# A change to a kernel

A Trainium2 kernel in raw Bass. Each change is traced through the code before it is run; then its result is given, and at the end why.

## The inputs

From the reference program:

~~~python
kernel_name = 'mk_vit_tower_postln_d1_tok_img768_r4_e30c38'
~~~

The reference program's inputs, by name, type and shape:

~~~text
x: float32 [16, 3, 96, 96]
L0_tok_W_emb: float32 [768, 192]
L0_tok_b_emb: float32 [192]
L0_tok_pos_embedding: float32 [1, 37, 192]
L0_tok_cls_token: float32 [1, 1, 192]
L0_attn_Wq: float32 [12, 192, 16]
L0_attn_Wk: float32 [12, 192, 16]
L0_attn_Wv: float32 [12, 192, 16]
L0_attn_bq: float32 [12, 16]
L0_attn_bk: float32 [12, 16]
L0_attn_bv: float32 [12, 16]
L0_attn_Wo: float32 [192, 192]
L0_attn_bo: float32 [192]
L0_ffn_Wr: float32 [192, 8]
L0_ffn_br: float32 [8]
L0_ffn_Wgu: float32 [8, 192, 384]
L0_ffn_bgu: float32 [8, 384]
L0_ffn_Wd: float32 [8, 192, 192]
L0_ffn_bd: float32 [8, 192]
~~~

## The kernel

This version passes the check below. Parts that the changes do not touch are left out, as marked.

~~~python
import math
from contextlib import ExitStack
import concourse.bass as bass
from concourse import mybir
F32 = mybir.dt.float32
F32R = mybir.dt.float32r
BF16 = mybir.dt.bfloat16
U32 = mybir.dt.uint32
ALU = mybir.AluOpType
ACT = mybir.ActivationFunctionType
AX_X = mybir.AxisListType.X
P = 128
IMAGES, SEQ, D = 16, 37, 192
TOKENS = IMAGES * SEQ
HALF = TOKENS // 2
DB = D - P
PATCH_DIM = 768
CHUNKS = PATCH_DIM // P
HEADS, HD = 12, 16
PAIRS, MEMBERS = IMAGES // 2, 2
QG = 3
QH = HEADS // QG
VG = 4
VH = HEADS // VG
VW = 64
PAIR_TOKENS = MEMBERS * SEQ
SCORES = HEADS * SEQ
KEYS = VH * SEQ
EXPERTS, INNER = 8, 192
FT = EXPERTS * INNER // P
TILES = 5
PADDED = TILES * P
LAST = TOKENS - (TILES - 1) * P
PARTS = [(0, 2), (2, 5)]
X_RING = 4
WE_GROUPS = ((0, 1), (1, 2), (2, 4), (4, 6))
KEYS_ON_ACT = 2
LOTS = 6
TL = FT // LOTS
LOT_GU = TL * P
LOT = 4 * LOT_GU + TL * D
PIECES = 2 * LOTS
PIECE = LOT // 2
STAGES = 4
ATT_SCALE = 0.25
ALPHA, LIMIT, EPS = 1.702, 7.0, 1e-5
SILU_LIMIT = ALPHA * LIMIT / (1.0 + math.exp(-ALPHA * LIMIT))
MASKED = -1e37
_COLS = [("pos_a", SEQ), ("pos_b", SEQ), ("bemb_a", 1), ("bemb_b", 1), ("cls_a", 1), ("cls_b", 1),
         ("bq", QG), ("bk", QG), ("bv", 2), ("bg", FT), ("bu", FT), ("br", EXPERTS),
         ("wr_a", EXPERTS), ("wr_b", EXPERTS), ("head_mask", QH), ("value_mask", VH * HD),
         ("causal", SEQ), ("ident", P), ("bd", D)]
COL = {}
_at = 0
# ... lines 55 to 57 left out
SMALL = _at
def part_range(part):
    a, b = PARTS[part]
    return a * P, min(b * P, TOKENS) - a * P
def build_program(nc, x_t, w_emb, small, w_qk, w_v, w_o, sel, w_experts, out):
    with ExitStack() as ctx:
        def sb(stack, name, shape, dt=F32):
            return stack.enter_context(nc.sbuf_tensor(name, shape, dt))
        def sem(name):
            return ctx.enter_context(nc.semaphore(name))
# ... lines 68 to 74 left out
        wr_sb = sb(ctx, "wr_sb", [P, 2, 2, EXPERTS], F32R)
        bd_sb = sb(ctx, "bd_sb", [P, 2, D], F32R)
        bd_hi, bd_lo = bd_sb[:, 0], bd_sb[:, 1]
        res_a = sb(ctx, "res_a", [P, PADDED])
        res_b = sb(ctx, "res_b", [P, PADDED])
        wo_sb = sb(ctx, "wo_sb", [P, 2, D])
        h1 = sb(ctx, "h1", [P, TILES, D])
        h1_ahi = sb(ctx, "h1_ahi", [P, PADDED], F32R)
        h1_alo = sb(ctx, "h1_alo", [P, PADDED], F32R)
# ... lines 84 to 96 left out
        route = sb(ctx, "route", [P, TILES, EXPERTS])
        route_st = sb(ctx, "route_st", [P, PADDED], F32R)
        sel_sb = sb(ctx, "sel_sb", [P, FT * P], F32R)
        warm = sb(ctx, "warm", [P, 1])
# ... lines 101 to 104 left out
        with ExitStack() as early:
# ... lines 106 to 112 left out
            wv_raw = sb(early, "wv_raw", [P, 2, D])
        experts = sb(ctx, "experts", [P, 2, LOTS, LOT], F32R)
        experts_hi, experts_lo = experts[:, 0], experts[:, 1]
        ctx_t = sb(ctx, "ctx_t", [P, 2, PADDED])
        with ExitStack() as att:
            keys = sb(att, "keys", [P, QG, PAIRS, QH, SEQ])
            values = sb(att, "values", [KEYS, MEMBERS, PAIRS, VG, VW])
            queries = sb(att, "queries", [P, QG, PAIRS, PAIR_TOKENS])
            rep = [sb(att, f"rep_{n}", [P, IMAGES, VH, SEQ], F32R) for n in ("ahi", "alo", "bst")]
            wv_hi = sb(att, "wv_hi", [P, 2, D], F32R)
            wv_lo = sb(att, "wv_lo", [P, 2, D], F32R)
            with ExitStack() as proj:
                wqk_hi = sb(proj, "wqk_hi", [P, 2, 2, QG, 3 * DB], F32R)
                wqk_lo = sb(proj, "wqk_lo", [P, 2, 2, QG, 3 * DB], F32R)
                h_ahi = sb(proj, "h_ahi", [P, TOKENS], F32R)
                h_alo = sb(proj, "h_alo", [P, TOKENS], F32R)
                h_bst = sb(proj, "h_bst", [P, TOKENS], F32R)
                key_bias = sb(proj, "key_bias", [P, KEYS_ON_ACT])
            shifted = sb(att, "shifted", [PAIR_TOKENS, 2, SCORES])
            expd = sb(att, "expd", [PAIR_TOKENS, 2, SCORES])
            probs = sb(att, "probs", [PAIR_TOKENS, 2, SCORES])
            probs_t = sb(att, "probs_t", [KEYS, 2, VG, PAIR_TOKENS])
            top_score = sb(att, "top_score", [PAIR_TOKENS, 2, HEADS])
            prob_sum = sb(att, "prob_sum", [PAIR_TOKENS, 2, HEADS])
            prob_inv = sb(att, "prob_inv", [PAIR_TOKENS, 2, HEADS])
        NMAX = part_range(1)[1]
        SPREAD_MORE = 5
        route_w = sb(ctx, "route_w", [EXPERTS, NMAX])
        route_dram = nc.dram_tensor("route_dram", (EXPERTS, NMAX), F32, kind="Internal").ap()
        GU_RING, RING = 7, 7
        up = sb(ctx, "up", [P, GU_RING, NMAX])
        silu = sb(ctx, "silu", [P, RING, NMAX])
        spread = sb(ctx, "spread", [P, RING + SPREAD_MORE, NMAX])
        glu = sb(ctx, "glu", [P, RING, NMAX])
        hid = sb(ctx, "hid", [P, RING, NMAX])
        hid_hi = sb(ctx, "hid_hi", [P, RING, NMAX], F32R)
        hid_lo = sb(ctx, "hid_lo", [P, RING, NMAX], F32R)
        y2 = sb(ctx, "y2", [P, 2, D])
        result = sb(ctx, "result", [P, TILES, D])
        bank = [ctx.enter_context(nc.psum_tensor(f"bank{i}", [P, 512], F32)) for i in range(8)]
        x_in = [sem(f"x_in{c}") for c in range(CHUNKS)]
        we_first_in, we_in, small_in, wqk_in, wv_in, wo_in, sel_in = (
            sem(n) for n in ("we_first_in", "we_in", "small_in", "wqk_in", "wv_in", "wo_in", "sel_in"))
        stage_in = [sem(f"stage_in{i}") for i in range(PIECES)]
        out_done = [sem(f"out_done{i}") for i in range(3)]
        shift2_done, last_done = sem("shift2_done"), sem("last_done")
        shift01_done, first_done = sem("shift01_done"), sem("first_done")
        warm_done = sem("warm_done")
        zeros_done = sem("zeros_done")
        zero_fill, v_zero = sem("zero_fill"), sem("v_zero")
        pool_zero = sem("pool_zero")
        prep_done = sem("prep_done")
        const_done, const_hi_done, const_lo_done, key_bias_done, bu1_done = (
            sem(n) for n in ("const_done", "const_hi_done", "const_lo_done", "key_bias_done", "bu1_done"))
        x_hi_done, x_lo_done = sem("x_hi_done"), sem("x_lo_done")
        we_hi_done, we_rest_done, we_lo_done = sem("we_hi_done"), sem("we_rest_done"), sem("we_lo_done")
        emb_chunk, emb_done = sem("emb_chunk"), sem("emb_done")
        res_b_part, res_done, h_hi_done, h_lo_done = sem("res_b_part"), sem("res_done"), sem("h_hi_done"), sem("h_lo_done")
        wqk_hi_done, wqk_lo_done = sem("wqk_hi_done"), sem("wqk_lo_done")
        qk_ps, q_done, k_done, k_act_done = (sem(n) for n in ("qk_ps", "q_done", "k_done", "k_act_done"))
        rep_done, v_ps, v_done = sem("rep_done"), sem("v_ps"), sem("v_done")
        mask_done = sem("mask_done")
        scores_ps, top_done, shift_done, exp_done = (
            sem(n) for n in ("scores_ps", "top_done", "shift_done", "exp_done"))
        sum_done, inv_done, probs_done = sem("sum_done"), sem("inv_done"), sem("probs_done")
        probs_ps, probs_t_done, ctx_ps, ctx_done = (
            sem(n) for n in ("probs_ps", "probs_t_done", "ctx_ps", "ctx_done"))
        y_ps, stats_done, mv_done, std_done, rstd_done, h1_done = (
            sem(n) for n in ("y_ps", "stats_done", "mv_done", "std_done", "rstd_done", "h1_done"))
        h1t_ps, h1_hi_done, h1_lo_done = sem("h1t_ps"), sem("h1_hi_done"), sem("h1_lo_done")
        logit_ps, router, share_done, route_done = (
            sem(n) for n in ("logit_ps", "router", "share_done", "route_done"))
        route_ps, route_hi_done, route_lo_done = (
            sem(n) for n in ("route_ps", "route_hi_done", "route_lo_done"))
        split_hi, split_done = sem("split_hi"), sem("split_done")
        wv_hi_done, wv_lo_done, sel_done = sem("wv_hi_done"), sem("wv_lo_done"), sem("sel_done")
        spread_ps, gate_ps, up_ps = sem("spread_ps"), sem("gate_ps"), sem("up_ps")
        route_w_done, route_out = sem("route_w_done"), sem("route_out")
        spread_in = [sem(f"spread_in{t}") for t in range(FT)]
        spread_done, up_done, silu_done, bg_done = (
            sem(n) for n in ("spread_done", "up_done", "silu_done", "bg_done"))
        glu_done, hid_done, hid_lo_last = sem("glu_done"), sem("hid_done"), sem("hid_lo_last")
        half_gap_done = sem("half_gap_done")
        hid_hi_done, hid_lo_done, down_ps = sem("hid_hi_done"), sem("hid_lo_done"), sem("down_ps")
        y2_half, y2_done, stats2_done, mv2_done, std2_done, rstd2_done, result_done = (
            sem(n) for n in ("y2_half", "y2_done", "stats2_done", "mv2_done", "std2_done", "rstd2_done", "result_done"))
        def col(name, rows=P):
            a, b = COL[name]
            return sm[0:rows, a:b]
        units = [(part, t) for part in range(2) for t in range(FT)]
        UNITS = len(units)
        SPREAD = (3, 3, ())
        HIDDEN = (4, 4, (14, 17, 20, 24))
        LO = (4, 4, (14, 17, 20, 24))
        DOWN = (7, 7, (12, 14, 17, 19, 21))
        def router_weights():
            return sm[:, COL["wr_a"][0]:COL["wr_b"][1]].rearrange("d (r e) -> d r e", r=2)
        def due(u, step):
            lag, first, sooner = step
            def upto(v):
                return min(UNITS, v + 1 - lag + sum(v >= c for c in sooner)) if v >= first else 0
            return range(upto(u - 1), upto(u))
        LO_ON_DVE = 1
        LAST_STEP = UNITS + DOWN[0] - len(DOWN[2])
        FIRST_PART_DOWN = next(u for u in range(LAST_STEP) if FT - 1 in due(u, DOWN))
        def tiles_down(u):
            return sum(PARTS[part][1] - PARTS[part][0] for part, _ in units[:u + 1])
        def acc(i, half=0):
            rows = LAST if i == TILES - 1 else P
            return bank[DOWN_BANK[i]][0:rows, half * D:(half + 1) * D]
        def expert_weights(t, half):
            at = (t % TL) * P
            return [slice((2 * r + half) * LOT_GU + at, (2 * r + half) * LOT_GU + at + P) for r in range(2)]
        def down_weights(t):
            at = 4 * LOT_GU + (t % TL) * D
            return slice(at, at + D)
        QK_BANK = (5, 6, 7, 4, 0, 1)
        SCORES_BANK, VALUES_BANK, PROBS_BANK, CTX_BANK = (6, 7), (4, 2), 5, 3
        Y_BANK = (0, 1, 7, 5, 3)
        H1T_BANK = ((2, 0), (5, 7))
        ROUTER_BANK = (4, 5)
        GATE_BANK, UP_BANK = (0, 2), (1, 6)
        DOWN_BANK = (4, 7, 5, 4, 3)
        def spread_slot(u):
            part, t = units[u]
            if part == 0:
                return u % RING
            return RING + t if t < SPREAD_MORE else t - SPREAD_MORE
        def owners(t):
            cuts = sorted({t * P, (t + 1) * P} | {c for c in range(0, FT * P, INNER) if t * P < c < (t + 1) * P})
            return [(c0 // INNER, c0 - t * P, c1 - t * P) for c0, c1 in zip(cuts, cuts[1:])]
        SPREAD_BANK = 3
        MASK_FROM = 4
        WARM_UP = 9
        POSITIONS = 16
        def slots(t, half):
            return t.rearrange("d (m p k) -> d p m k", m=MEMBERS, p=PAIRS)[:, 4 * half:4 * half + 4]
        def qk_bank(g, w):
            return bank[QK_BANK[2 * g + 1 - w]][:, 0:HALF].rearrange("d (p k) -> d p k", p=PAIRS)
        def by_pair(t):
            return t.rearrange("d (p m k) -> d p m k", p=PAIRS // 2, m=MEMBERS)
# ... lines 254 to 281 left out
            def store(n, a, b):
                sp.dma_start(out[a * P:b * P, :].rearrange("(i t) d -> t i d", t=P), result[:, a:b, :])\
                    .then_inc(out_done[n], 16)
# ... lines 285 to 293 left out
        def _(pool):
# ... lines 295 to 298 left out
            for n, (a, b) in enumerate(WE_GROUPS):
                if a == 0:
                    pool.wait_ge(we_hi_done, 1)
                else:
                    pool.wait_ge(we_rest_done, n)
                pool.tensor_tensor(we_sb[:, a:b, 2 * P:3 * P], we_raw[:, a:b, 0:P],
# ... lines 305 to 330 left out
            def split_lo(k):
                lot, cols = k // 2, slice(k % 2 * PIECE, (k % 2 + 1) * PIECE)
                pool.wait_ge(split_hi, k + 1)
                pool.tensor_tensor(experts_lo[:, lot, cols], stage[:, k % STAGES, :],
                                   experts_hi[:, lot, cols].bitcast(F32), ALU.subtract).then_inc(split_done, 1)
            split_lo(0)
            split_lo(1)
# ... lines 338 to 353 left out
            def hidden_lo(u):
                n = part_range(units[u][0])[1]
                r = u % RING
                pool.wait_ge(hid_hi_done, u + 1)
                if u >= RING:
                    pool.wait_ge(down_ps, tiles_down(u - RING))
                pool.tensor_tensor(hid_lo[:, r, 0:n], hid[:, r, 0:n], hid_hi[:, r, 0:n].bitcast(F32),
                                   ALU.subtract).then_inc(hid_lo_done, 1)
# ... lines 362 to 366 left out
        def _(act):
            def deviations(*tiles):
                for i in tiles:
                    act.wait_ge(mv_done, i + 1)
                    act.activation(std[:, i:i + 1], mv[:, i, 1:2], ACT.Sqrt, bias=eps[:]).then_inc(std_done, 1)
            def h1_rounded(part):
                c0 = PARTS[part][0] * P
                n = (PARTS[part][1] - PARTS[part][0]) * P
                bank_a, bank_b = H1T_BANK[part]
                act.wait_ge(h1t_ps, 2 * part + 1)
                act.activation(h1_ahi[:, c0:c0 + n], bank[bank_a][:, 0:n], ACT.Copy).then_inc(h1_hi_done, 1)
                act.wait_ge(h1t_ps, 2 * part + 2)
                act.activation(h1_bst[0:DB, c0:c0 + n], bank[bank_b][0:DB, 0:n], ACT.Copy)\
                    .then_inc(h1_hi_done, 1)
            def shares(part):
                a, b = PARTS[part]
                act.wait_ge(router, 6 * part + 5)
                act.activation(half_gap[:, a:b], gap[:, a:b], ACT.Tanh, scale=0.5).then_inc(half_gap_done, 1)
                act.wait_ge(half_gap_done, part + 1)
                for k, sign in ((0, 0.5), (1, -0.5)):
                    act.activation(share[:, k, a:b], half_gap[:, a:b], ACT.Copy, bias=0.5, scale=sign)\
                        .then_inc(share_done, 1)
            def route_rounded(part):
                a, b = PARTS[part]
                act.wait_ge(route_ps, part + 1)
                if part == 1:
                    act.activation(route_w[:], bank[ROUTER_BANK[part]][0:EXPERTS, 0:NMAX], ACT.Copy,
                                   scale=1.0 / ALPHA).then_inc(route_w_done, 1)
                act.activation(route_st[0:EXPERTS, a * P:b * P],
                               bank[ROUTER_BANK[part]][0:EXPERTS, 0:(b - a) * P],
                               ACT.Copy).then_inc(route_hi_done, 1)
# ... lines 398 to 414 left out
            act.activation(wv_hi[:], wv_raw[:], ACT.Copy).then_inc(wv_hi_done, 1)
            act.activation(ident_bf[:], col("ident"), ACT.Copy).then_inc(const_done, 1)
            act.activation(causal_bf[:], col("causal"), ACT.Copy).then_inc(const_done, 1)
            for n in range(4):
                half, res, dst = n % 2, (res_a[:], res_b[0:DB, :])[n // 2], (h_ahi[:], h_bst[0:DB, :])[n // 2]
                cols = slice(half * HALF, (half + 1) * HALF)
                act.wait_ge(res_done, n + 1)
                act.activation(slots(dst, half), by_pair(res[:, cols]), ACT.Copy).then_inc(h_hi_done, 1)
                if n == 1:
                    act.wait_ge(sel_in, 16)
                    act.activation(sel_sb[:], sel_raw[:], ACT.Copy).then_inc(sel_done, 1)
            def split_hi_piece(k):
                lot, cols = k // 2, slice(k % 2 * PIECE, (k % 2 + 1) * PIECE)
                act.wait_ge(stage_in[k], 16)
                act.activation(experts_hi[:, lot, cols], stage[:, k % STAGES, :], ACT.Copy).then_inc(split_hi, 1)
            act.wait_ge(emb_done, 4)
            split_hi_piece(0)
            split_hi_piece(1)
            act.wait_ge(pool_zero, 2)
            for g in range(QG):
# ... lines 435 to 443 left out
                for m in range(MEMBERS):
                    rows = slice(m * DB, (m + 1) * DB)
                    act.activation(queries[rows, g, :, m * SEQ:(m + 1) * SEQ], src[rows], ACT.Identity,
                                   bias=sm[rows, COL["bq"][0] + g:COL["bq"][0] + g + 1]).then_inc(q_done, 1)
            pads = values[:].rearrange("k m p g c -> k (m p g) c")[:, :, VH * HD:VW]
            act.wait_ge(zeros_done, 1)
# ... lines 450 to 491 left out
            def gating(u):
                part, t = units[u]
                n = part_range(part)[1]
                act.wait_ge(gate_ps, u + 1)
                if u == 0:
                    act.wait_ge(bg_done, 1)
                if u >= RING:
                    act.wait_ge(glu_done, u - RING + 1)
                act.activation(silu[:, u % RING, 0:n], bank[GATE_BANK[u % 2]][:, 0:n], ACT.Silu,
                               bias=bg_scaled[:, t:t + 1], scale=ALPHA).then_inc(silu_done, 1)
# ... lines 502 to 505 left out
            def hidden_hi(u):
                n = part_range(units[u][0])[1]
                r = u % RING
                act.wait_ge(hid_done, u + 1)
                if u >= RING:
                    act.wait_ge(down_ps, tiles_down(u - RING))
                act.activation(hid_hi[:, r, 0:n], hid[:, r, 0:n], ACT.Copy).then_inc(hid_hi_done, 1)
            for u in range(LAST_STEP):
                if 1 < u < UNITS:
# ... lines 515 to 549 left out
        def _(dve):
            dve.memset(zeros_bf[:], 0.0).then_inc(zeros_done, 1)
            dve.memset(eps[:], EPS).then_inc(prep_done, 1)
            dve.memset(route_st[:].bitcast(F32), 0.0).then_inc(prep_done, 1)
            dve.memset(res_a[:, TOKENS:PADDED], 0.0).then_inc(prep_done, 1)
            dve.memset(res_b[:], 0.0).then_inc(prep_done, 1)
# ... lines 556 to 567 left out
            for part, rows in (("a", P), ("b", DB)):
                pos, bias, cls = (col(f"{n}_{part}", rows) for n in ("pos", "bemb", "cls"))
                dve.tensor_scalar(pos[:, 1:SEQ], pos[:, 1:SEQ], bias, None, ALU.add).then_inc(prep_done, 1)
                dve.tensor_scalar(pos[:, 0:1], pos[:, 0:1], cls, None, ALU.add).then_inc(prep_done, 1)
            dve.tensor_scalar(key_bias[:], col("head_mask")[:, 0:KEYS_ON_ACT],
                              sm[:, COL["bk"][0] + QG - 1:COL["bk"][0] + QG], None, ALU.mult)\
# ... lines 574 to 581 left out
            def embedded(n):
                half, res, rows, part = n % 2, (res_a[:], res_b[0:DB, :])[n // 2], (P, DB)[n // 2], "ab"[n // 2]
                dve.wait_ge(emb_done, n + 1)
                dve.tensor_tensor(
                    res[:, half * HALF:(half + 1) * HALF].rearrange("d (b k) -> d b k", k=SEQ),
                    bank[n][0:rows, 0:HALF].rearrange("d (b k) -> d b k", k=SEQ),
                    col(f"pos_{part}", rows).unsqueeze(1).broadcast_to([rows, IMAGES // 2, SEQ]),
                    ALU.add).then_inc(res_done if n < 2 else res_b_part, 1)
                if n >= 2:
                    dve.wait_ge(res_b_part, n - 1)
# ... lines 592 to 594 left out
            def rests(n):
                half, res = n % 2, (res_a[:], res_b[0:DB, :])[n // 2]
                hi, lo = ((h_ahi[:], h_alo[:]), (h_bst[0:DB, :], h_bst[DB:P, :]))[n // 2]
                dve.wait_ge(res_done, n + 1)
                dve.wait_ge(h_hi_done, n + 1)
                dve.tensor_tensor(slots(lo, half), by_pair(res[:, half * HALF:(half + 1) * HALF]),
                                  slots(hi.bitcast(F32), half), ALU.subtract).then_inc(h_lo_done, 1)
# ... lines 602 to 615 left out
            def value_rows(p):
                dve.wait_ge(v_ps, p + 1)
                src = bank[VALUES_BANK[p % 2]][0:KEYS, 0:MEMBERS * D].rearrange("k (s c) -> k s c", c=VH * HD)
                keep = col("value_mask", KEYS).unsqueeze(1).broadcast_to([KEYS, MEMBERS * VG, VH * HD])
                dst = values[:, :, p, :, 0:VH * HD]
                dve.tensor_tensor(dst, src.rearrange("k (m g) c -> k m g c", m=MEMBERS),
                                  keep.rearrange("k (m g) c -> k m g c", m=MEMBERS), ALU.mult)\
                    .then_inc(v_done, 1)
            def by_head(t):
                return t.rearrange("q (h k) -> q h k", h=HEADS)
# ... lines 626 to 647 left out
            def norm_stats(i):
                dve.wait_ge(y_ps, i + 1)
                dve.bn_stats(stats[:, i, :], bank[Y_BANK[i]][:, 0:D]).then_inc(stats_done, 1)
                dve.wait_ge(stats_done, i + 1)
                dve.bn_aggr(mv[:, i, :], stats[:, i, :]).then_inc(mv_done, 1)
            def norm_apply(i):
                dve.wait_ge(std_done, i + 1)
                dve.reciprocal(rstd[:, i:i + 1], std[:, i:i + 1]).then_inc(rstd_done, 1)
                dve.wait_ge(rstd_done, i + 1)
                dve.wait_ge(mv_done, i + 1)
                dve.tensor_scalar(h1[:, i, :], bank[Y_BANK[i]][:, 0:D], mv[:, i, 0:1], rstd[:, i:i + 1],
                                  ALU.subtract, ALU.mult).then_inc(h1_done, 1)
            def h1_rests(part):
                c0 = PARTS[part][0] * P
                n = (PARTS[part][1] - PARTS[part][0]) * P
                bank_a, bank_b = H1T_BANK[part]
                dve.wait_ge(h1_hi_done, 2 * part + 1)
                dve.tensor_tensor(h1_alo[:, c0:c0 + n], bank[bank_a][:, 0:n],
                                  h1_ahi[:, c0:c0 + n].bitcast(F32), ALU.subtract).then_inc(h1_lo_done, 1)
                dve.wait_ge(h1_hi_done, 2 * part + 2)
                dve.tensor_tensor(h1_bst[DB:P, c0:c0 + n], bank[bank_b][0:DB, 0:n],
                                  h1_bst[0:DB, c0:c0 + n].bitcast(F32), ALU.subtract).then_inc(h1_lo_done, 1)
# ... lines 670 to 693 left out
            def choose(part, steps=range(5)):
                a, b = PARTS[part]
                n = b - a
                for step in steps:
                    if step == 0:
# ... lines 699 to 704 left out
                        dve.wait_ge(router, 6 * part + 1)
                        dve.tensor_tensor(logits[:, a:b, :], logits[:, a:b, :], both[:, :, 1], ALU.add)\
                            .then_inc(router, 1)
                    if step == 1:
# ... lines 709 to 729 left out
            def share_out(part):
                a, b = PARTS[part]
                n = b - a
                dve.wait_ge(route_done, 3 * part + 1)
                dve.wait_ge(share_done, 2 * part + 2)
                for k in range(2):
                    ins = dve.tensor_tensor(pick[:, k, a:b, :], pick[:, k, a:b, :],
                                            share[:, k, a:b].unsqueeze(2).broadcast_to([P, n, EXPERTS]),
                                            ALU.mult)
                ins.then_inc(route_done, 1)
                dve.wait_ge(route_done, 3 * part + 2)
                dve.tensor_tensor(route[:, a:b, :], pick[:, 0, a:b, :], pick[:, 1, a:b, :], ALU.add)\
                    .then_inc(route_done, 1)
            def route_rests(part):
                a, b = PARTS[part]
                dve.wait_ge(route_hi_done, part + 1)
                dve.tensor_tensor(route_st[32:40, a * P:b * P], bank[ROUTER_BANK[part]][0:EXPERTS, 0:(b - a) * P],
                                  route_st[0:EXPERTS, a * P:b * P].bitcast(F32), ALU.subtract)\
                    .then_inc(route_lo_done, 1)
            def ups(u):
                part, t = units[u]
                if u == 0:
                    dve.wait_ge(bu1_done, 1)
                n = part_range(part)[1]
                dve.wait_ge(up_ps, u + 1)
                if u >= GU_RING:
                    dve.wait_ge(hid_done, u - GU_RING + 1)
                dve.tensor_scalar(up[:, u % GU_RING, 0:n], bank[UP_BANK[u % 2]][:, 0:n], bu1[:, t:t + 1], LIMIT + 1.0,
                                  ALU.add, ALU.min).then_inc(up_done, 1)
            def weighted(u):
                n = part_range(units[u][0])[1]
                r = u % RING
                dve.wait_ge(silu_done, u + 1)
                if u < FT:
                    dve.wait_ge(spread_done, u + 1)
                else:
                    dve.wait_ge(spread_in[u - FT], 16 * len(owners(u - FT)))
                if u >= RING:
                    dve.wait_ge(hid_done, u - RING + 1)
                dve.scalar_tensor_tensor(out=glu[:, r, 0:n], in0=silu[:, r, 0:n], scalar=SILU_LIMIT,
                                         in1=spread[:, spread_slot(u), 0:n], op0=ALU.min, op1=ALU.mult)\
                    .then_inc(glu_done, 1)
            def hidden(u):
                n = part_range(units[u][0])[1]
                r = u % RING
                dve.wait_ge(glu_done, u + 1)
                dve.wait_ge(up_done, u + 1)
                if u >= RING:
                    dve.wait_ge(hid_hi_done, u - RING + 1)
                    dve.wait_ge(hid_lo_done, u - RING + 1)
                dve.scalar_tensor_tensor(out=hid[:, r, 0:n], in0=up[:, u % GU_RING, 0:n], scalar=1.0 - LIMIT,
                                         in1=glu[:, r, 0:n], op0=ALU.max, op1=ALU.mult).then_inc(hid_done, 1)
            def hidden_lo(u):
                n = part_range(units[u][0])[1]
                r = u % RING
                dve.wait_ge(hid_hi_done, u + 1)
                if u >= RING:
                    dve.wait_ge(down_ps, tiles_down(u - RING))
                dve.tensor_tensor(hid_lo[:, r, 0:n], hid[:, r, 0:n], hid_hi[:, r, 0:n].bitcast(F32),
                                  ALU.subtract).then_inc(hid_lo_last, 1)
            def sum_h1(i):
                dve.wait_ge(down_ps, tiles_down(FT - 1))
                dve.tensor_tensor(y2[:, i, :], acc(i), h1[:, i, :], ALU.add).then_inc(y2_half, 1)
                dve.wait_ge(y2_half, i + 1)
                dve.tensor_tensor(y2[:, i, :], y2[:, i, :], acc(i, 1), ALU.add).then_inc(y2_done, 1)
            def before_norm(i):
                return y2[:, i, :] if i < 2 else acc(i)
            def sum_stats(*tiles):
                for i in tiles:
                    rows = LAST if i == TILES - 1 else P
                    if i < 2:
                        dve.wait_ge(y2_done, i + 1)
                    else:
                        dve.wait_ge(down_ps, tiles_down(UNITS - 1) - (TILES - 1 - i))
                    dve.bn_stats(stats[0:rows, i, :], before_norm(i)).then_inc(stats2_done, 1)
                for n, i in enumerate(tiles):
                    rows = LAST if i == TILES - 1 else P
                    dve.wait_ge(stats2_done, tiles[0] + n + 1)
                    dve.bn_aggr(mv[0:rows, i, :], stats[0:rows, i, :]).then_inc(mv2_done, 1)
            def results(lot, tiles):
                a, b = PARTS[lot]
                dve.wait_ge(std2_done, lot + 1)
                dve.reciprocal(rstd[:, a:b], std[:, a:b]).then_inc(rstd2_done, 1)
                dve.wait_ge(rstd2_done, lot + 1)
                if lot == 1:
                    i = TILES - 1
                    dve.scalar_tensor_tensor(out=shift2[0:LAST, :], in0=mv[0:LAST, i, 0:1], scalar=-1.0,
                                             in1=rstd[0:LAST, i:i + 1], op0=ALU.mult, op1=ALU.mult)\
                        .then_inc(shift2_done, 1)
                for i in tiles:
                    rows = LAST if i == TILES - 1 else P
                    dve.tensor_scalar(result[0:rows, i, :], before_norm(i), mv[0:rows, i, 0:1],
                                      rstd[0:rows, i:i + 1], ALU.subtract, ALU.mult).then_inc(result_done, 1)
            norm_stats(2)
            h1_rests(0)
            norm_apply(2)
            norm_stats(3)
            norm_apply(3)
            norm_stats(4)
            choose(0, [0, 1, 2])
            ups(0)
            norm_apply(4)
            choose(0, [3, 4])
            for u in range(LAST_STEP):
                for v in due(u, HIDDEN):
                    if v < UNITS - 1:
                        weighted(v)
                    hidden(v)
                if u == UNITS - 1:
                    weighted(u)
                if 0 < u < UNITS:
                    ups(u)
                if u == 0:
                    share_out(0)
                if u == 2:
                    route_rests(0)
                if u == 4:
                    h1_rests(1)
                if u in (7, 8, 9):
                    choose(1, [(0, 2, 4)[u - 7]])
                for v in due(u, LO):
                    if v >= UNITS - LO_ON_DVE:
                        hidden_lo(v)
                if u in (7, 8):
                    choose(1, [(1, 3)[u - 7]])
                if u == 9:
                    share_out(1)
                if u == 12:
                    route_rests(1)
                if u == FIRST_PART_DOWN:
                    sum_h1(0)
                    sum_h1(1)
                if u == FIRST_PART_DOWN + 2:
                    sum_stats(0, 1)
            dve.wait_ge(std2_done, 1)
            dve.reciprocal(rstd[:, 0:2], std[:, 0:2]).then_inc(rstd2_done, 1)
            dve.wait_ge(rstd2_done, 1)
            dve.scalar_tensor_tensor(out=shift01[:], in0=mv[:, 0:2, 0], scalar=-1.0, in1=rstd[:, 0:2],
                                     op0=ALU.mult, op1=ALU.mult).then_inc(shift01_done, 1)
            sum_stats(2, 3, 4)
            dve.wait_ge(mv2_done, TILES)
            results(1, (2, 3))
        @block.tensor
        def _(pe):
            pe.wait_ge(zeros_done, 1)
            for _ in range(WARM_UP):
                pe.matmul(bank[7][:, :], zeros_bf[:, 0:P], zeros_bf[:], start=True, stop=True)
            a_hi, a_lo, b_both = slice(0, P), slice(2 * P, 3 * P), slice(P, 2 * P)
            HI_TERMS = ((0, a_hi), (1, a_hi), (2, b_both), (3, b_both), (0, a_lo), (1, a_lo))
            LO_TERMS = ((0, a_hi), (1, a_hi), (2, b_both), (3, b_both))
            def embed(b, w, x, c, start, stop):
                half = b % 2
                return pe.matmul(bank[b][:, 0:HALF], we_sb[:, c, w],
                                 x[:, c % X_RING, half * HALF:(half + 1) * HALF], start=start, stop=stop)
            for c in range(CHUNKS - 1):
                pe.wait_ge(we_lo_done, 2 * next(n + 1 for n, (a, b) in enumerate(WE_GROUPS) if a <= c < b))
                pe.wait_ge(x_hi_done, c + 1)
                for b, w in HI_TERMS:
                    embed(b, w, x_hi, c, c == 0 and w is not a_lo, False)
                pe.wait_ge(x_lo_done, c + 1)
                for b, w in LO_TERMS:
                    mm = embed(b, w, x_lo, c, False, False)
                mm.then_inc(emb_chunk, 1)
            pe.wait_ge(we_lo_done, 2 * len(WE_GROUPS))
            pe.wait_ge(x_hi_done, CHUNKS)
            pe.wait_ge(x_lo_done, CHUNKS)
            for out_bank in range(4):
                c = CHUNKS - 1
                for terms, x in ((HI_TERMS, x_hi), (LO_TERMS, x_lo)):
                    for b, w in terms:
                        if b == out_bank:
                            mm = embed(b, w, x, c, False, x is x_lo)
                mm.then_inc(emb_done, 1)
            A_HI, A_LO, B_ALL = ((wqk_hi, 0, h_ahi), (wqk_lo, 0, h_ahi)), ((wqk_hi, 0, h_alo),), \
                ((wqk_hi, 1, h_bst), (wqk_lo, 1, h_bst))
            def query_keys(n, terms):
                g, w = n // 2, 1 - n % 2
                for m in range(MEMBERS):
                    wc = slice(DB - m * DB, DB - m * DB + P)
                    hc = slice(m * HALF, (m + 1) * HALF)
                    for wt, r, h in terms:
                        mm = pe.matmul(bank[QK_BANK[n]][:, 0:HALF], wt[:, w, r, g, wc], h[:, hc],
                                       start=(h is h_ahi and m == 0 and wt is wqk_hi),
                                       stop=(h is h_bst and m == 1 and wt is wqk_lo))
                if h is h_bst:
                    mm.then_inc(qk_ps, 1)
            EARLY = 4
            pe.wait_ge(wqk_lo_done, 2)
# ... lines 918 to 926 left out
            for n in range(2 * QG):
                if n < EARLY:
                    query_keys(n, B_ALL)
                else:
                    query_keys(n, A_HI + A_LO + B_ALL)
            def scores(p):
# ... lines 933 to 937 left out
                if p >= MASK_FROM:
                    pe.wait_ge(mask_done, p - MASK_FROM + 1)
                else:
                    if p >= 2:
                        pe.wait_ge(shift_done, p - 1)
                    pe.matmul(ps[0:PAIR_TOKENS, 0:SCORES].rearrange("q (h k) -> q h k", h=HEADS),
                              ident_bf[0:PAIR_TOKENS, 0:PAIR_TOKENS],
                              causal_bf[0:PAIR_TOKENS, :].unsqueeze(1).broadcast_to([PAIR_TOKENS, HEADS, SEQ]),
                              start=True, stop=False)
                for g in range(QG):
                    mm = pe.matmul(ps[0:PAIR_TOKENS, g * QH * SEQ:(g + 1) * QH * SEQ], queries[:, g, p, :],
                                   keys[:, g, p].rearrange("d h k -> d (h k)"), start=False,
                                   stop=(p >= MASK_FROM or g == QG - 1),
                                   skip_group_check=(p >= MASK_FROM))
                mm.then_inc(scores_ps, 1)
            def pair_values(p):
                if p == 0:
# ... lines 955 to 959 left out
                for m in range(MEMBERS):
                    terms = ((rep[0], wv_hi, 0), (rep[0], wv_lo, 0), (rep[1], wv_hi, 0),
                             (rep[2], wv_hi, 1), (rep[2], wv_lo, 1))
                    for k, (h, wt, r) in enumerate(terms):
                        mm = pe.matmul(bank[VALUES_BANK[p % 2]][0:KEYS, m * D:(m + 1) * D],
                                       h[:, m * PAIRS + p].rearrange("d v k -> d (v k)"), wt[:, r, :],
                                       start=(k == 0), stop=(k == 4))
                mm.then_inc(v_ps, 1)
            def turn(p):
                pe.wait_ge(probs_done, p + 1)
                if p >= 1:
                    pe.wait_ge(probs_t_done, p)
                for g in range(VG):
                    mm = pe.transpose(bank[PROBS_BANK][0:KEYS, g * PAIR_TOKENS:(g + 1) * PAIR_TOKENS],
                                      probs[:, p % 2, g * KEYS:(g + 1) * KEYS],
                                      sm[0:PAIR_TOKENS, COL["ident"][0]:COL["ident"][0] + PAIR_TOKENS])
                mm.then_inc(probs_ps, 1)
            def contexts(p):
                pe.wait_ge(probs_t_done, p + 1)
# ... lines 979 to 983 left out
                for m in range(MEMBERS):
                    for g in range(VG):
                        r0, c0 = VW * (g % 2), (g // 2) * PAIR_TOKENS + m * SEQ
                        mm = pe.matmul(bank[CTX_BANK][r0:r0 + VW, c0:c0 + SEQ], values[:, m, p, g, :],
                                       probs_t[:, p % 2, g, m * SEQ:(m + 1) * SEQ], start=True, stop=True)
                mm.then_inc(ctx_ps, 1)
            ident = col("ident")
            def project(i):
                cols = slice(i * P, (i + 1) * P)
                y = bank[Y_BANK[i]]
                pe.matmul(y[:, 0:D], ctx_t[:, 0, cols], wo_sb[:, 0, :], start=True, stop=False)
                pe.matmul(y[:, 0:D], ctx_t[:, 1, cols], wo_sb[:, 1, :], start=False, stop=False)
                pe.matmul(y[:, 0:P], res_a[:, cols], ident, start=False, stop=False)
                pe.matmul(y[:, P:D], res_b[:, cols], ident[:, 0:DB], start=False, stop=True)\
                    .then_inc(y_ps, 1)
            def turn_h1(part):
                a, b = PARTS[part]
                pe.wait_ge(h1_done, b)
                for r, (c0, c1) in enumerate(((0, P), (P, D))):
                    for i in range(a, b):
                        mm = pe.transpose(bank[H1T_BANK[part][r]][0:c1 - c0, (i - a) * P:(i - a + 1) * P],
                                          h1[:, i, c0:c1], ident)
                    mm.then_inc(h1t_ps, 1)
            def router_logits(part, tiles):
                a, b = PARTS[part]
# ... lines 1009 to 1013 left out
                for i in tiles:
                    cols = slice(i * P, (i + 1) * P)
                    for k, (h, r) in enumerate(((h1_ahi, 0), (h1_alo, 0), (h1_bst, 1))):
                        mm = pe.matmul(bank[ROUTER_BANK[part]][:, (i - a) * 2 * EXPERTS:(i - a + 1) * 2 * EXPERTS],
                                       h[:, cols], wr_sb[:, r].rearrange("d s e -> d (s e)"),
                                       start=(k == 0), stop=(k == 2))
                if tiles[-1] == b - 1:
                    mm.then_inc(logit_ps, 1)
            def gate_up(u):
                part, t = units[u]
                t0, n = part_range(part)
                lot = t // TL
                if t == 0:
                    pe.wait_ge(h1_lo_done, 2 * part + 2)
                if part == 0 and t % TL == 0:
                    pe.wait_ge(split_done, 2 * lot + 2)
                for which, done, used in ((0, gate_ps, silu_done), (1, up_ps, up_done)):
                    if u >= 2:
                        pe.wait_ge(used, u - 1)
                    ps = bank[(GATE_BANK, UP_BANK)[which][u % 2]][:, 0:n]
                    wa, wb = expert_weights(t, which)
                    terms = ((experts_hi, wa, h1_ahi), (experts_lo, wa, h1_ahi), (experts_hi, wa, h1_alo),
                             (experts_hi, wb, h1_bst), (experts_lo, wb, h1_bst))
                    for k, (wt, w, h) in enumerate(terms):
                        mm = pe.matmul(ps, wt[:, lot, w], h[:, t0:t0 + n], start=(k == 0), stop=(k == 4))
                    mm.then_inc(done, 1)
            def routes(part):
                a, b = PARTS[part]
                pe.wait_ge(route_done, 3 * part + 3)
                for i in range(a, b):
                    mm = pe.transpose(bank[ROUTER_BANK[part]][0:EXPERTS, (i - a) * P:(i - a + 1) * P],
                                      route[:, i, :], ident)
                mm.then_inc(route_ps, 1)
            def spreads(u):
                part, t = units[u]
                t0, n = part_range(part)
                if t == 0:
                    pe.wait_ge(route_lo_done, part + 1)
                if u:
                    pe.wait_ge(spread_done, u)
                pe.matmul(bank[SPREAD_BANK][:, 0:n], sel_sb[:, t * P:(t + 1) * P], route_st[:, t0:t0 + n],
                          start=True, stop=True).then_inc(spread_ps, 1)
            def down(u):
                part, t = units[u]
                a, b = PARTS[part]
                if u < UNITS - LO_ON_DVE:
                    pe.wait_ge(hid_lo_done, u + 1)
                else:
                    pe.wait_ge(hid_lo_last, u - (UNITS - LO_ON_DVE) + 1)
                for i in range(a, b):
                    rows = LAST if i == TILES - 1 else P
                    cols = slice((i - a) * P, (i - a) * P + rows)
                    if part == 0:
                        both = bank[DOWN_BANK[i]][:, 0:2 * D]
                        if t == 0:
                            pe.wait_ge(h1_lo_done, 4)
                            pe.matmul(both, route_st[:, i * P:(i + 1) * P], bd_sb[:].rearrange("e s d -> e (s d)"),
                                      start=True, stop=False, skip_group_check=True)
                        pe.matmul(both.rearrange("t (s d) -> t s d", s=2), hid_hi[:, u % RING, cols],
                                  experts[:, :, t // TL, down_weights(t)], start=False, stop=False,
                                  skip_group_check=True)
                        mm = pe.matmul(acc(i), hid_lo[:, u % RING, cols], experts_hi[:, t // TL, down_weights(t)],
                                       start=False, stop=(t == FT - 1), skip_group_check=True)
                        mm.then_inc(down_ps, 1)
                        continue
                    if t == 0:
                        if i == TILES - 1:
                            pe.wait_ge(spread_done, FT)
                        if i == TILES - 2:
                            pe.wait_ge(y2_done, 1)
                        for k, wt in enumerate((bd_hi, bd_lo)):
                            pe.matmul(acc(i), route_st[:, i * P:i * P + rows], wt,
                                      start=(k == 0), stop=False, skip_group_check=True)
                    for k, (h, wt) in enumerate(((hid_hi, experts_hi), (hid_lo, experts_hi),
                                                 (hid_hi, experts_lo))):
                        mm = pe.matmul(acc(i), h[:, u % RING, cols], wt[:, t // TL, down_weights(t)],
                                       start=False, stop=(t == FT - 1 and k == 2), skip_group_check=True)
                    mm.then_inc(down_ps, 1)
            pair_values(0)
            for p in range(PAIRS + 4):
                if p < PAIRS:
                    scores(p)
                if 1 <= p <= 2:
                    pair_values(p)
                if 2 <= p < PAIRS - 1:
                    pair_values(p + 1)
                if 3 <= p < PAIRS + 3:
                    turn(p - 3)
                if p == PAIRS + 3:
                    pe.wait_ge(ctx_done, 2 * 6)
                    pe.wait_ge(shift_done, PAIRS)
                    project(2)
                    turn_h1(0)
                if p >= 4:
                    contexts(p - 4)
                if p == 7:
                    pe.wait_ge(wo_in, 16)
                    pe.wait_ge(ctx_done, 2 * 2)
                    project(0)
                if p == 8:
                    pe.wait_ge(ctx_done, 2 * 4)
                    project(1)
            pe.wait_ge(ctx_done, 2 * 7)
            project(3)
            pe.wait_ge(ctx_done, 2 * PAIRS)
            project(4)
            router_logits(0, (0, 1))
            pe.wait_ge(sel_done, 1)
            for u in range(LAST_STEP):
                if u == 2:
                    turn_h1(1)
                if u < UNITS:
                    gate_up(u)
                if u == UNITS:
                    for i in range(*PARTS[1]):
                        rows = LAST if i == TILES - 1 else P
                        pe.matmul(acc(i), ident[:, 0:rows], h1[:, i, :], start=False, stop=False,
                                  skip_group_check=True)
                if u == 2:
                    routes(0)
                for v in due(u, SPREAD)[:1]:
                    if v < FT:
                        spreads(v)
                if u == 6:
                    router_logits(1, (2, 3, 4))
                for v in due(u, DOWN):
                    down(v)
                if u == 11:
                    routes(1)
                for v in due(u, SPREAD)[1:]:
                    if v < FT:
                        spreads(v)
_OUTS = [((TOKENS, D), "float32")]
def kernel(**inputs):
    import numpy as np
    import concourse.bacc as bacc
    from concourse.bass_utils import run_bass_kernel_spmd
    x = np.asarray(inputs["x"])
    f = {k: np.asarray(v) for k, v in inputs.items()}
    side = 6
    px = 16
    patches = x.reshape(IMAGES, 3, side, px, side, px).transpose(0, 2, 4, 1, 3, 5)
    patches = patches.reshape(IMAGES, SEQ - 1, PATCH_DIM)
    patches = np.pad(patches, ((0, 0), (1, 0), (0, 0))).reshape(TOKENS, PATCH_DIM)
    x_t = patches.T.reshape(CHUNKS, P, TOKENS).transpose(1, 0, 2)
    w_emb = f["L0_tok_W_emb"].reshape(CHUNKS, P, D).transpose(1, 0, 2)
    def a_b(w):
        return np.stack([w[:P], np.concatenate([w[P:], w[P:]])], axis=1)
    def flat(w):
        return w.transpose(1, 0, 2).reshape(D, HEADS * HD)
    w_qk = np.stack([a_b(flat(f["L0_attn_Wq"])), a_b(flat(f["L0_attn_Wk"]))], axis=1)
# ... lines 1165 to 1176 left out
    def put(name, a):
        c0, c1 = COL[name]
        small[:a.shape[0], c0:c1] = a.reshape(a.shape[0], -1)
    pos = f["L0_tok_pos_embedding"][0, :SEQ].T
    for part, rows in (("a", slice(0, P)), ("b", slice(P, D))):
        put(f"pos_{part}", pos[rows])
        put(f"bemb_{part}", f["L0_tok_b_emb"][rows][:, None])
        put(f"cls_{part}", f["L0_tok_cls_token"].reshape(-1)[rows][:, None])
    for name, b in (("bq", f["L0_attn_bq"]), ("bk", f["L0_attn_bk"])):
        t = b.reshape(QG, QH * HD).T
# ... lines 1187 to 1193 left out
    put("wr_b", wr[:, 1])
    rows = np.arange(P)
    put("head_mask", (rows[:, None] % DB // HD == np.arange(QH)).astype(np.float32))
    keys = np.arange(KEYS)
    put("value_mask", (keys[:, None] // SEQ == np.arange(VH * HD) // HD).astype(np.float32))
    queries = np.arange(PAIR_TOKENS) % SEQ
    put("causal", np.where(np.arange(SEQ) > queries[:, None], MASKED, 0.0).astype(np.float32))
    put("ident", np.eye(P, dtype=np.float32))
    bd = np.zeros((40, D), np.float32)
    bd[0:EXPERTS] = f["L0_ffn_bd"]
# ... lines 1204 to 1213 left out
    def lots(w):
        return w.reshape(P, LOTS, -1)
    w_experts = np.concatenate([lots(g_ab[:, 0]), lots(u_ab[:, 0]), lots(g_ab[:, 1]), lots(u_ab[:, 1]),
                                lots(w_d)], axis=2)
    nc = bacc.Bacc("TRN2", target_bir_lowering=False, num_devices=1)
    arrays, args = {}, []
    for name, a in (("x_t", x_t), ("w_emb", w_emb), ("small", small), ("w_qk", w_qk), ("w_v", w_v),
                    ("w_o", wo), ("sel", sel), ("w_experts", w_experts)):
        arrays[name] = np.ascontiguousarray(a)
        args.append(nc.dram_tensor(name, a.shape, mybir.dt.from_np(a.dtype), kind="ExternalInput").ap())
    args.append(nc.dram_tensor("out_0", (TOKENS, D), F32, kind="ExternalOutput").ap())
# ... lines 1225 to 1228 left out
~~~

## The check

Each version is built for the chip and then run in the instruction-level simulator with its race detector on. The run must end, and the outputs must be finite and agree with the reference within bounds. A version can fail by a data race, a semaphore race, a deadlock, NaN or inf, wrong values, a read of memory that it has not written, or a refusal by the build. The simulator fills memory that was never written with NaN and refuses most reads of bytes that still belong to an earlier tile.

## Change 1, to the kernel above

~~~diff
--- before.py
+++ after.py
@@ -148,6 +148,7 @@
         hid_hi = sb(ctx, "hid_hi", [P, RING, NMAX], F32R)
         hid_lo = sb(ctx, "hid_lo", [P, RING, NMAX], F32R)
         y2 = sb(ctx, "y2", [P, 2, D])
+        late = sb(ctx, "late", [P, 2, D])
         result = sb(ctx, "result", [P, TILES, D])
         bank = [ctx.enter_context(nc.psum_tensor(f"bank{i}", [P, 512], F32)) for i in range(8)]
         x_in = [sem(f"x_in{c}") for c in range(CHUNKS)]
@@ -194,6 +195,7 @@
         glu_done, hid_done, hid_lo_last = sem("glu_done"), sem("hid_done"), sem("hid_lo_last")
         half_gap_done = sem("half_gap_done")
         hid_hi_done, hid_lo_done, down_ps = sem("hid_hi_done"), sem("hid_lo_done"), sem("down_ps")
+        late_done = sem("late_done")
         y2_half, y2_done, stats2_done, mv2_done, std2_done, rstd2_done, result_done = (
             sem(n) for n in ("y2_half", "y2_done", "stats2_done", "mv2_done", "std2_done", "rstd2_done", "result_done"))
         def col(name, rows=P):
@@ -212,8 +214,10 @@
             def upto(v):
                 return min(UNITS, v + 1 - lag + sum(v >= c for c in sooner)) if v >= first else 0
             return range(upto(u - 1), upto(u))
+        WIDE = 19
         LO_ON_DVE = 1
         LAST_STEP = UNITS + DOWN[0] - len(DOWN[2])
+        LATE_STEP = 1 + next(u for u in range(LAST_STEP) if WIDE in due(u, DOWN))
         FIRST_PART_DOWN = next(u for u in range(LAST_STEP) if FT - 1 in due(u, DOWN))
         def tiles_down(u):
             return sum(PARTS[part][1] - PARTS[part][0] for part, _ in units[:u + 1])
@@ -835,6 +839,10 @@
                     if v < UNITS - 1:
                         weighted(v)
                     hidden(v)
+                if u == LATE_STEP:
+                    dve.wait_ge(down_ps, tiles_down(WIDE))
+                    for i in range(2, TILES - 1):
+                        dve.tensor_tensor(late[:, i - 2, :], acc(i, 1), h1[:, i, :], ALU.add).then_inc(late_done, 1)
                 if u == UNITS - 1:
                     weighted(u)
                 if 0 < u < UNITS:
@@ -1076,11 +1084,25 @@
                                        start=False, stop=(t == FT - 1), skip_group_check=True)
                         mm.then_inc(down_ps, 1)
                         continue
+                    if i < TILES - 1 and u == WIDE + 1:
+                        pe.wait_ge(late_done, TILES - 3)
+                    if i < TILES - 1 and u <= WIDE:
+                        both = bank[DOWN_BANK[i]][:, 0:2 * D]
+                        if t == 0:
+                            if i == TILES - 2:
+                                pe.wait_ge(y2_done, 1)
+                            pe.matmul(both, route_st[:, i * P:(i + 1) * P], bd_sb[:].rearrange("e s d -> e (s d)"),
+                                      start=True, stop=False, skip_group_check=True)
+                        pe.matmul(both.rearrange("t (s d) -> t s d", s=2), hid_hi[:, u % RING, cols],
+                                  experts[:, :, t // TL, down_weights(t)], start=False, stop=False,
+                                  skip_group_check=True)
+                        mm = pe.matmul(acc(i), hid_lo[:, u % RING, cols], experts_hi[:, t // TL, down_weights(t)],
+                                       start=False, stop=False, skip_group_check=True)
+                        mm.then_inc(down_ps, 1)
+                        continue
                     if t == 0:
                         if i == TILES - 1:
                             pe.wait_ge(spread_done, FT)
-                        if i == TILES - 2:
-                            pe.wait_ge(y2_done, 1)
                         for k, wt in enumerate((bd_hi, bd_lo)):
                             pe.matmul(acc(i), route_st[:, i * P:i * P + rows], wt,
                                       start=(k == 0), stop=False, skip_group_check=True)
@@ -1125,10 +1147,11 @@
                 if u < UNITS:
                     gate_up(u)
                 if u == UNITS:
+                    pe.wait_ge(late_done, TILES - 3)
                     for i in range(*PARTS[1]):
                         rows = LAST if i == TILES - 1 else P
-                        pe.matmul(acc(i), ident[:, 0:rows], h1[:, i, :], start=False, stop=False,
-                                  skip_group_check=True)
+                        pe.matmul(acc(i), ident[:, 0:rows], h1[:, i, :] if i == TILES - 1 else late[:, i - 2, :],
+                                  start=False, stop=False, skip_group_check=True)
                 if u == 2:
                     routes(0)
                 for v in due(u, SPREAD)[:1]:
~~~

### Trace

1. The diff, in order.
- New SBUF tensor `late` [P, 2, D], 1536 bytes per partition, placed before `result`.
- New semaphore `late_done`.
- `WIDE = 19`, and `LATE_STEP`, one after the step at which unit 19 is due in `DOWN`.
- DVE loop: at `LATE_STEP`, a wait on `down_ps`, then `late[:, i - 2, :] = acc(i, 1) + h1[:, i, :]` for tiles 2 and 3 (banks 5 and 4).
- PE `down`: part 1 tiles 2 and 3 use 384-column matmuls up to unit 19, a `late_done` wait at unit 20, and the `y2_done` wait moved into the wide branch.
- PE at `u == UNITS`: a `late_done` wait, and the identity matmul reads `late` for tiles 2 and 3.

2. Space. The total lacks left-out tensors, but the feed-forward buffers come after `att` closes, so they reuse its range. From `route_w` to `result`: 1344 + 6·9408 + 16128 + 1536 + 3840 = 79296 bytes, now 80832. The `att` set needs 14208 + 16384 + 7104 + 21312 + 3072 = 62080, plus `proj` at 18432 + 7104 + 8 = 25544, so 87624. The earlier peak is larger by more than 6 KiB, so the new tensor does not raise it.

3. Does the reuse make a race? Counted from the shared start, `late` covers 73920 to 75456 and `result` begins at 75456. Underneath lie `probs_t`, the small softmax tensors and part of `wqk_lo`. Their work precedes `project(4)`, whose results feed `h1`, then the whole feed-forward. The first write of `late` waits for `down_ps` 48, far down that chain.

4. Schedule by hand. For `DOWN`, upto(v) = v - 6 + the number of passed thresholds. upto(16) = 12 and upto(17) = 14, so step 17 does units 12 and 13. upto(20) = 18 and upto(21) = 20, so step 21 does 18 and 19. upto(22) = 21, so step 22 does 20. Hence `LATE_STEP` is 22. The tail runs through `LAST_STEP` = 24 + 7 - 5 = 26, steps 0 to 25.

5. First wide trip, unit 12, t = 0. Tile 2 writes bank 5 columns 0 to 383 with `start=True`; columns 0 to 191 take `bd_hi`, 192 to 383 take `bd_lo`. The Trainium skill's PSUM page states that a first matmul clears the bits of the whole bank over the written quadrants. Does anything live in bank 5 then? `routes(1)` wrote it at step 11; ACT reads it in `route_rounded(1)`, DVE in `route_rests(1)` at DVE step 12. `down(12)` waits for `hid_lo_done` 13, which follows `hidden(12)`, later on the same FIFO DVE queue and issued at step 15 (`HIDDEN` upto(14) = 12, upto(15) = 13). The ACT reads precede `route_hi_done`, which `route_rests` awaits. The wider columns have the same ordering as the narrow ones.

6. Tile 3 in bank 4, shared with tile 0. `if i == TILES - 2: pe.wait_ge(y2_done, 1)` stands before the starting matmul. `y2_done` reaches 1 only after `sum_h1(0)` has read both halves. Removing the line from the narrow branch loses nothing, because tile 3 at t = 0 always has u = 12 ≤ 19. Tile 4 keeps its `spread_done` wait and its narrow start in bank 3.

7. Middle trip, unit 16. `hid_hi` times `experts[:, :, lot, ...]` puts the high product in the first half and the low product in the second; `hid_lo` times `experts_hi` adds into the first. Shapes are 128 rows by [2, 192], within 512 columns. One `down_ps` increment per tile remains, so `tiles_down` still counts correctly.

8. Read at step 22. `tiles_down(19)` = 12·2 + 8·3 = 48. The forty-eighth increment is unit 19's tile 4, and matmuls complete in order, so every wide write of tiles 2 and 3 is done. Can PE then write bank 5 or 4 while DVE reads? Unit 20's tile 2 stops at `pe.wait_ge(late_done, TILES - 3)`, value 2, and exactly two additions increment it. Gate and up use banks 0, 2, 1, 6, and tile 4 uses bank 3. There is no bank collision.

9. Is the read legal while the accumulation is open? No stop flag precedes it in the wide branch. The Trainium skill's PSUM page says hardware allows a synchronised mid-group read, and the matmuls carry `skip_group_check=True`. The first-part second half is also read without a stop of its own, though its bank does get one on the first half. How strict the simulator is here is a small residual risk. Each addition has one PSUM and one SBUF fp32 input, writes SBUF, and uses 128 partitions.

10. Deadlock? DVE at step 22 runs `weighted(21)` and `hidden(21)` first, which need `silu_done` 22, from `gate_up(21)` at PE step 21. It then needs `down(19)`, also PE step 21. That needs `hid_lo_done` 20, from `hidden(19)` at DVE step 20 (`HIDDEN` upto(19) = 18, upto(20) = 20), already issued, through ACT and Pool. `hidden_lo(19)` needs only `tiles_down(12)`. `gate_up(21)` needs `up_done` 20, and `ups(19)` is done. PE at step 22 issues `gate_up(22)`, needing `up_done` 21 from `ups(20)`, before it waits for `late_done`. The interleaving of the ACT loop is partly left out, but its printed `gating` and `hidden_hi` waits ask nothing of DVE past step 22 for unit 19. No cycle closes.

11. After the switch. From unit 20 tiles 2 and 3 take the three narrow terms, including `hid_hi` by `experts_lo`, into columns 0 to 191, whose bits are set, so they add. At step 24 PE has waited for `late_done` before reading `late`, and `ident[:, 0:rows]` carries its 128 rows. `late` holds h1 plus `bd_lo` and the low products of units 12 to 19. Summed: both bias parts, all three products for units 12 to 23, and h1, each once. Does tile 4 lose h1? It still reads `h1[:, i, :]` with 80 columns of identity.

12. Semaphores. `late_done` has only DVE as incrementer, and both PE waits ask for its final value 2. `y2_done` and `down_ps` keep their producers. `late` is written in two disjoint slices, and read only after both.

13. The riskiest new access is DVE's read of `acc(i, 1)` between wide and narrow writes; the `down_ps` wait at 48 closes the front and the unit 20 `late_done` wait closes the back. The sums balance and no cycle was found. The forecast is a pass, with the open-group read as the remaining doubt.

Verdict before the run: it passes the check (chance of passing: 88 in 100).

### Result

The version passed the check.

## Why change 1 passed

A near version failed with a data race:

~~~text
PsumBankConflict: PSUM bank conflict (core 0): DVE READ(bank5) and the earlier PE WRITE(bank5) both use PSUM bank 5, partitions 0-31, and nothing orders them: the earlier instruction is PE instruction #721 and engine DVE is only synchronized with PE instructions through #718.
Prior Instruction I-2120 :  PE Matmult out=[dt.float32@bank5_set:[[512, 128], [1, 192]]] in=[dt.float32r@experts_set+13888:[[16896, 128], [1, 192]], dt.float32r@hid_hi_set+1680:[[2352, 128], [1, 128]]] start_tensor_calc=False stop_tensor_calc=False tile_size=(128, 128) tile_position=(0, 0)  update:S[down_ps]++1
[cut]
~~~

From that version to this one:

~~~diff
--- before.py
+++ after.py
@@ -215,8 +215,8 @@
                 return min(UNITS, v + 1 - lag + sum(v >= c for c in sooner)) if v >= first else 0
             return range(upto(u - 1), upto(u))
-        WIDE = 18
+        WIDE = 19
         LO_ON_DVE = 1
         LAST_STEP = UNITS + DOWN[0] - len(DOWN[2])
-        LATE_STEP = next(u for u in range(LAST_STEP) if WIDE in due(u, DOWN))
+        LATE_STEP = 1 + next(u for u in range(LAST_STEP) if WIDE in due(u, DOWN))
         FIRST_PART_DOWN = next(u for u in range(LAST_STEP) if FT - 1 in due(u, DOWN))
         def tiles_down(u):
@@ -840,12 +840,12 @@
                         weighted(v)
                     hidden(v)
+                if u == LATE_STEP:
+                    dve.wait_ge(down_ps, tiles_down(WIDE))
+                    for i in range(2, TILES - 1):
+                        dve.tensor_tensor(late[:, i - 2, :], acc(i, 1), h1[:, i, :], ALU.add).then_inc(late_done, 1)
                 if u == UNITS - 1:
                     weighted(u)
                 if 0 < u < UNITS:
                     ups(u)
-                if u == LATE_STEP:
-                    dve.wait_ge(down_ps, tiles_down(WIDE))
-                    for i in range(2, TILES - 1):
-                        dve.tensor_tensor(late[:, i - 2, :], acc(i, 1), h1[:, i, :], ALU.add).then_inc(late_done, 1)
                 if u == 0:
                     share_out(0)
@@ -1085,4 +1085,6 @@
                         mm.then_inc(down_ps, 1)
                         continue
+                    if i < TILES - 1 and u == WIDE + 1:
+                        pe.wait_ge(late_done, TILES - 3)
                     if i < TILES - 1 and u <= WIDE:
                         both = bank[DOWN_BANK[i]][:, 0:2 * D]
~~~

The change holds at DVE's new read of the second half of banks 5 and 4 in the middle of accumulation, at `LATE_STEP` 22. In front, `dve.wait_ge(down_ps, tiles_down(WIDE))` waits for 12·2 + 8·3 = 48, the last matmul of unit 19. Behind, `pe.wait_ge(late_done, TILES - 3)` at `u == WIDE + 1` holds unit 20's writes of tiles 2 and 3 until both additions are done.

The near version had `WIDE = 18` and lacked the second wait in `down`. DVE waited for 45, while PE could run on into unit 19. The message names that pair: `hid_hi_set+1680` is slot 5 (1680 / 336), columns from 0, so unit 19, tile 2. `experts_set+13888` is the low half, lot 3, second tile, so t = 7, again unit 19. PE #721 is the third narrow term, and DVE was synchronized only through #718.

That matmul writes columns 0 to 191 and DVE reads 192 to 383, so the conflict is of bank, not of address. The rule comes from the message and from the PSUM page: two engines must not use one bank and quadrant at once. Moving only `WIDE` to 19 would leave unit 20 equally unordered (not run); the added wait decides.

On a chip. No chip run of this version is shown, and a pass in the simulator leaves that open.

The trace in hindsight. The forecast was right. Step 8 decided it, by naming the wait at 48 in front and the `late_done` wait of unit 20 behind.

Step 3 is false: "`late` covers 73920 to 75456 and `result` begins at 75456". Those bytes are `y2`; `late` covers 75456 to 76992 and `result` begins at 76992. So "`probs_t`, the small softmax tensors" do not lie under it either: they end at 75392, and only `wqk_lo` (71296 to 80512) does.

The run settles step 9's doubt about the open-group read in the simulator. Step 10 rested partly on the left-out ACT loop, and the pass settles its deadlock question there.

To carry over. When a change lets a vector engine read a PSUM bank in mid-accumulation, check both sides: a wait for the last earlier matmul, and a wait that holds the next matmul into that bank until the read is done, even when the columns differ.
